# A change to a kernel

A Trainium2 kernel in raw Bass. Each change is traced through the code before it is run; then its result is given, and at the end why.

## The inputs

The reference program's inputs, by name, type and shape:

~~~text
x: float32 [3125, 256]
src: int32 [50000]
dst: int32 [50000]
edge_attr_32: float32 [50000, 32]
L0_gnn_W_down: float32 [64, 256]
L0_gnn_b_down: float32 [64]
L0_gnn_W_time: float32 [64, 32]
L0_gnn_b_time: float32 [64]
L0_gnn_W_fusion: float32 [64, 128]
L0_gnn_b_fusion: float32 [64]
L0_gnn_W_up: float32 [256, 64]
L0_gnn_b_up: float32 [256]
L0_ffn_router_w: float32 [32, 256]
L0_ffn_router_b: float32 [32]
L0_ffn_W1: float32 [32, 256, 64]
L0_ffn_b1: float32 [32, 64]
L0_ffn_W2: float32 [32, 64, 256]
L0_ffn_b2: float32 [32, 256]
~~~

## The kernel

This version passes the check below. Parts that the changes do not touch are left out, as marked.

~~~python
from contextlib import ExitStack
import numpy as np
import concourse.bass as bass
from concourse import mybir
P = 128
NODES, CH, EDGES, ED = 3125, 256, 50000, 32
AD = 64
EXPERTS = 32
NB = -(-NODES // P)
CHUNKS, PAIRS, BATCH = 7, 4, 7
CT = PAIRS * 2 * BATCH
ET = CHUNKS * CT
GRP, GRPS = 4, 5
# ... lines 14 to 17 left out
PER_BANK, SLOT = 7, 72
BANK = 512
XT = NB + EXPERTS - 1
PRE = 5
NG = NB // PRE
assert NB % PRE == 0
RING = 4
EPS = 1e-5
f32, bf16, i32, u32 = mybir.dt.float32, mybir.dt.bfloat16, mybir.dt.int32, mybir.dt.uint32
ALU, ACT = mybir.AluOpType, mybir.ActivationFunctionType
AXX = mybir.AxisListType.X
ds = bass.ds
class Count:
    def __init__(self, eng, sem):
        self.eng, self.sem, self.n = eng, sem, 0
    def after(self, ins):
        ins.then_inc(self.sem, 1)
        self.n = self.n + 1
        self.eng.wait_ge(self.sem, self.n)
    def loop(self, i, start, stop, steps, body):
        n0 = self.n
        self.n = n0 + (i - start) * steps
        base = self.n
        body(i)
        self.n = n0 + (stop - start) * steps
def program(nc, x, src, attr_3, attr_1, wd_t, bd, wt_t, bt, wf_t, bf, wu_t, bu, rw_t, rb, w1, b1, w2, b2, out):
    ctx = ExitStack()
    with ctx:
        def sb(name, shape, dt=f32):
            return ctx.enter_context(nc.sbuf_tensor(name, shape, dt))
        def sem(name):
            return ctx.enter_context(nc.semaphore(name))
# ... lines 50 to 52 left out
        table = sb("table", [1, CHUNKS + 1, P], i32)
        ident = sb("ident", [P, P])
        ones = sb("ones", [P, P])
        before = sb("before", [P, P])
        iota_i = sb("iota_i", [P, P], i32)
        iota = sb("iota", [P, P])
# ... lines 59 to 65 left out
        chunk_base = sb("chunk_base", [P, CHUNKS])
        src_i = sb("src_i", [P, ET], i32)
        tmp_i = sb("tmp_i", [P, ET], i32)
        blk = sb("blk", [P, ET])
# ... lines 70 to 77 left out
        cend = sb("cend", [P, EXPERTS + 1])
        cnt = sb("cnt", [P, EXPERTS])
        nt_i = sb("nt_i", [P, EXPERTS], i32)
        nt = sb("nt", [P, EXPERTS])
        tend = sb("tend", [P, EXPERTS])
        base = sb("base", [P, EXPERTS])
        le = sb("le", [P, EXPERTS])
# ... lines 85 to 87 left out
        idx_ring = sb("idx_ring", [P, 2, BATCH], u32)
        edges_sb = sb("edges_sb", [P, 2, PIECE * ROW])
        node_oh = sb("node_oh", [P, GRPS, GRP * P])
        bt_sb = sb("bt_sb", [1, AD])
        wd_sb = sb("wd_sb", [P, 2, AD])
        bd_sb = sb("bd_sb", [AD, 1])
        wt_sb = sb("wt_sb", [3 * ED + 1, 3 * AD])
        wf_sb = sb("wf_sb", [P, AD])
# ... lines 96 to 103 stand in the diff
        x1n = sb("x1n", [P, NB, CH])
        nrm = sb("nrm", [P, PRE, CH])
        flat_n = x1n[:, :, :].rearrange("p b c -> p (b c)")
        tmean = flat_n[:, 0:NB * AD]
        combT = flat_n[:, NB * AD:NB * (AD + P)]
        mean5 = sb("mean5", [P, PRE, 2 * AD])
        stats = sb("stats", [P, PRE, 6])
        mv5 = sb("mv5", [P, PRE, 2])
        mv = sb("mv", [P, NB, 2])
        rstd = sb("rstd", [P, NB])
# ... lines 114 to 121 stand in the diff
        sums = ctx.enter_context(nc.psum_tensor("sums", [P, 4 * BANK], f32))
        tfp = ctx.enter_context(nc.psum_tensor("tfp", [P, 2 * BANK], f32))
        trp = ctx.enter_context(nc.psum_tensor("trp", [P, BANK], f32))
        mmp = ctx.enter_context(nc.psum_tensor("mmp", [P, BANK], f32))
        banks = [sums[:, k * BANK:(k + 1) * BANK] for k in range(4)]
        tf_p = [tfp[:, h * BANK:(h + 1) * BANK] for h in range(2)]
        HALF = PRE * P // 2
        fused_p = [mmp[0:AD, 0:HALF], trp[0:AD, 0:HALF]]
        up_p = [banks[r % 4][:, 0:CH] for r in range(PRE)]
        lg_p = [b[:, 0:EXPERTS] for b in (*banks, trp[:, :])]
        rt_p = [b[:, 0:2 * P] for b in (*tf_p, mmp)]
        nf_p = banks[0][0:AD, 0:P]
        tok_p = [b[:, 0:2 * P] for b in tf_p]
        hid_p = [b[:, 0:AD] for b in (mmp, trp)]
        hT_p = [b[0:AD, 0:P] for b in banks[2:4]]
        res_p = [b[:, 0:CH] for b in banks[0:2]]
        slots = sums[:, :].rearrange("p (k c) -> p k c", k=4)
        before_p, total_p, table_p = mmp[:, 0:EXPERTS], mmp[:, 64:64 + EXPERTS], mmp[0:1, 128:256]
        consts = sem("consts")
        ones_set = sem("ones_set")
        src_in, x_in, gw_in, mw_in, late_in = sem("src_in"), sem("x_in"), sem("gw_in"), sem("mw_in"), sem("late_in")
        cleared = sem("cleared")
        tok_cleared = sem("tok_cleared")
        wt_zero = sem("wt_zero")
        attr_in = [sem(f"attr_in{h}") for h in range(2)]
        tf_done = [sem(f"tf_done{h}") for h in range(2)]
        ring_ready = [sem(f"ring_ready{h}") for h in range(2)]
        scattered = [sem(f"scattered{h}") for h in range(2)]
        edges_in = [sem(f"edges_in{h}") for h in range(2)]
        oh_ready = [sem(f"oh_ready{r}") for r in range(GRPS)]
        oh_used = [sem(f"oh_used{r}") for r in range(GRPS)]
        dve_step, act_step, pe_step, pool_step = sem("dve_step"), sem("act_step"), sem("pe_step"), sem("pool_step")
        cnt_ready, cnt_sum, off_ready, off_row, table_ready, rows_ready = (
            sem("cnt_ready"), sem("cnt_sum"), sem("off_ready"), sem("off_row"), sem("table_ready"), sem("rows_ready"))
        var_ready, std_ready, xn_ready = sem("var_ready"), sem("std_ready"), sem("xn_ready")
# ... lines 157 to 163 stand in the diff
        tok_loaded = [sem(f"tok_loaded{h}") for h in range(RING)]
        tok_tr, tok_trc, hid_done, hid_ready, ht_done, ht_ready, o_done, o_ready = (
            sem("tok_tr"), sem("tok_trc"), sem("hid_done"), sem("hid_ready"), sem("ht_done"), sem("ht_ready"),
            sem("o_done"), sem("o_ready"))
        stored = [sem(f"stored{h}") for h in range(RING)]
        gathered = [sem(f"gathered{h}") for h in range(5)]
# ... lines 170 to 177 stand in the diff
                  (("dve", nc.vector), ("pool", nc.gpsimd), ("pe", nc.tensor))}
        def expert_steps(eng, step, group=None):
            def steps(t, n=RING):
                values = (group(t),) if group else ()
                for r in range(n):
                    step(t + r, r, *values)
            steps(0)
            steps(RING)
            with eng.Fori(2, XT // RING) as m:
                steps(m * RING)
            steps(XT, 3)
        LATE = 7 + 4 * 3
        block = ctx.enter_context(nc.Block())
        @block.sync
        def _(sp):
            sp.dma_start(src_i[:, :], src.rearrange("(p t) -> p t", p=P)).then_inc(src_in, 16)
            def clear(c, i):
                dst = edges_sorted[:, :].rearrange("(c p j) f -> c p (j f)", c=CHUNKS, p=P)
                sp.dma_start(dst[ds(c, 1), :, i * PIECE * ROW:(i + 1) * PIECE * ROW].rearrange("o p n -> (o p) n"),
                             empty_row[:, :]).then_inc(cleared, 16)
            def attributes(q, first=False):
                for h in range(2):
                    if not first:
                        sp.wait_ge(tf_done[h], q)
                    sp.dma_start(attr_sb[0:3 * ED, h, 0:2 * P], attr_3[:, ds((2 * q + h) * 2 * P, 2 * P)]).then_inc(attr_in[h], 16)
                    sp.dma_start(attr_sb[0:ED, h, 2 * P:3 * P], attr_1[:, ds((2 * q + h) * P, P)]).then_inc(attr_in[h], 16)
            def load_piece(c, i):
                if i == 0:
                    for h in range(2):
                        sp.wait_ge(scattered[h], BATCH * 16 * PAIRS * (c + 1))
                sp.wait_ge(oh_used[-1], 1 + PAIRS * c + i)
                sp.dma_start(edges_sb[:, i % 2, :], edges_sorted[:, :].rearrange("(c p j) f -> c p (j f)", c=CHUNKS, p=P)
                             [ds(c, 1), :, i * PIECE * ROW:(i + 1) * PIECE * ROW].rearrange("o p n -> (o p) n")
                             ).then_inc(edges_in[i % 2], 16)
            attributes(0, first=True)
            sp.wait_ge(wt_zero, 1)
            sp.wait_ge(consts, 1)
            for i in range(PAIRS):
                clear(0, i)
            for k in range(3):
                sp.dma_start(wt_sb[k * ED:(k + 1) * ED, k * AD:(k + 1) * AD], wt_t).then_inc(gw_in, 16)
                sp.dma_start(wt_sb[3 * ED:3 * ED + 1, k * AD:(k + 1) * AD], bt).then_inc(gw_in, 16)
            sp.dma_start(bt_sb[:, :], bt).then_inc(gw_in, 16)
            sp.dma_start(xs[:, :, :], x.rearrange("(b p) c -> p b c", p=P)).then_inc(x_in, 16)
# ... lines 222 to 241 stand in the diff
                        load_piece(s - 1, 0)
                        load_piece(s - 1, 1)
                    elif i < PAIRS - 1:
                        load_piece(s - 1, i + 1)
            def clear_next(s, i):
                if i == 0:
                    sp.wait_ge(cleared, 16 * PAIRS * (s + 1))
                clear(s + 1, i)
            def share(s, i):
                clear_next(s, i)
                if i == 0:
                    n = EXPERTS // 4 * 2 * AD
                    sp.dma_start(w1_sb[:, ds((s - 1) * n, n)], w1[:, ds((s - 1) * n, n)]).then_inc(late_in, 16)
                elif i == 1:
                    n = EXPERTS // 4 * CH
                    sp.dma_start(w2_sb[0:AD, ds((s - 1) * n, n)], w2[:, ds((s - 1) * n, n)]).then_inc(late_in, 16)
                    sp.dma_start(w2_sb[AD:AD + 1, ds((s - 1) * n, n)], b2[:, ds((s - 1) * n, n)]).then_inc(late_in, 16)
                elif i == 2:
                    dst = tok_sorted[:, :].rearrange("(s p k j) c -> s p k (j c)", s=4, p=P, j=2)
                    sp.dma_start(dst[ds(s - 1, 1)].rearrange("o p k n -> (o p) k n"),
                                 zeros[:, :].rearrange("p (o n) -> p o n", o=1).to_broadcast([P, XT // 8, 2 * CH])
                                 ).then_inc(tok_cleared, 16)
            with sp.Fori(1, 5) as s:
# ... lines 265 to 267 left out
            for i in range(PAIRS):
                load_piece(CHUNKS - 1, i)
            sp.wait_ge(tok_scat, 16 * NB)
            def load_tile(t, r, first=False):
                if not first:
                    sp.wait_ge(tok_tr, t - RING + 1)
                sp.dma_start(tok_in[:, r, :], tok_sorted[ds(t * P, P), :]).then_inc(tok_loaded[r], 16)
            for r in range(RING):
                load_tile(r, r, first=True)
            with sp.Fori(1, XT // RING) as m:
                for r in range(RING):
                    load_tile(m * RING + r, r)
            with sp.Fori(0, NODES // P) as b:
                sp.wait_ge(y_ready, b + 1)
                sp.dma_start(out[ds(b * P, P), :], xs[:, ds(b, 1), :].rearrange("p o c -> p (o c)")).then_inc(y_out, 16)
# ... lines 283 to 286 left out
        def _(pool):
# ... lines 288 to 293 left out
            pool.iota(iota_i[:, :], pattern=[[1, P]], base=0, channel_multiplier=0).then_inc(consts, 1)
            pool.iota(part_i[:, :], pattern=[[1, 1]], base=0, channel_multiplier=1).then_inc(consts, 1)
# ... lines 296 to 302 left out
            with pool.Fori(0, CHUNKS) as s:
                pool.wait_ge(cleared, 16 * PAIRS * (s + 1))
                settled(pool)
                with pool.Fori(0, PAIRS) as i:
                    for h in range(2):
                        pool.wait_ge(ring_ready[h], 1 + 3 * (PAIRS * s + i + 1))
# ... lines 309 to 313 left out
            pool.wait_ge(x1n_kept, NB)
            pool.wait_ge(tok_cleared, 64)
            pool.wait_ge(tok_rows, 1)
            for b in range(NB):
                pool.indirect_dma_start(tok_sorted[:, :], bass.IndirectOffsetOnAxis(ap=rows_i[:, b:b + 1].bitcast(u32), axis=0),
                                        x1n[:, b, :], None).then_inc(tok_scat, 16)
            with pool.Fori(0, XT // RING) as m:
                for r in range(RING):
                    pool.wait_ge(o_ready, m * RING + r + 1)
                    settled(pool)
                    pool.dma_start(tok_out[ds((m * RING + r) * P, P), :], tok_res[:, r, :]).then_inc(stored[r], 16)
            for r in range(RING):
                pool.wait_ge(stored[r], 16 * (XT // RING))
            pool.wait_ge(tok_scat, 16 * NB)
            for b in range(NB):
                pool.indirect_dma_start(x1n[:, b, :], None, tok_out[:, :],
                                        bass.IndirectOffsetOnAxis(ap=rows_i[:, b:b + 1].bitcast(u32), axis=0)
                                        ).then_inc(gathered[b // 5], 16)
        @block.scalar
        def _(act):
            def batches(q, first=False):
                for h in range(2):
                    act.wait_ge(tf_done[h], q + 1)
                    if not first:
                        act.wait_ge(scattered[h], BATCH * 16 * q)
                    r = ring[:, h, :].rearrange("p (j f) -> p j f", f=ROW)
                    act.activation(r[:, :, 0:AD], tfp[:, h * BANK:h * BANK + BATCH * AD].rearrange("p (j f) -> p j f", f=AD),
                                   ACT.Relu).then_inc(ring_ready[h], 1)
                    act.activation(r[:, :, ROW - 1], lo[:, ds((2 * q + h) * BATCH, BATCH)], ACT.Copy).then_inc(ring_ready[h], 1)
                    act.activation(idx_ring[:, h, :], rows_i[:, ds((2 * q + h) * BATCH, BATCH)], ACT.Copy
                                   ).then_inc(ring_ready[h], 1)
# ... lines 345 to 347 left out
            def prepare(b):
                act.wait_ge(tr_done, 1 + b + 1)
                act.activation(xT[:, 0, :], trp[:, 0:2 * P], ACT.Copy).then_inc(tr_copied, 1)
                act.wait_ge(nf_done, b + 1)
# ... lines 352 to 372 stand in the diff
                act.activation(combT[AD:P, ds(g * PRE * P, 4 * P)], tf_p[0][AD:P, :], ACT.Copy).then_inc(mt_copied, 1)
                act.activation(combT[AD:P, ds((g * PRE + 4) * P, P)], tf_p[1][AD:P, 0:P], ACT.Copy).then_inc(mt_copied, 1)
            def fused(g):
                act.wait_ge(fu_done, g + 1)
                act.wait_ge(up_done, 1 + PRE * g)
                for k, half in enumerate(fused_p):
                    act.activation(fT[0:AD, k * HALF:(k + 1) * HALF], half, ACT.Relu, bias=bf_sb[:, 0:1]).then_inc(fu_ready, 1)
            means_transposed(0)
            with act.Fori(0, NG - 1) as g:
                fused(g)
# ... lines 383 to 394 stand in the diff
                    act.wait_ge(tok_tr, t + 1)
                    if not (isinstance(t, int) and t < 2):
                        act.wait_ge(hid_done, t - 1)
                    act.activation(xT[:, h, :], tok_p[h], ACT.Copy).then_inc(tok_trc, 1)
                j = t - 2
                if not (isinstance(t, int) and (j < 0 or j >= XT)):
# ... lines 401 to 407 stand in the diff
            st = Count(dve, dve_step)
            V = nc.vector
            dve.wait_ge(consts, 3)
            V.memset(wt_sb[:, :], 0.0).then_inc(wt_zero, 1)
            V.memset(ones[:, :], 1.0).then_inc(dve_step, 1)
            V.memset(attr_sb[3 * ED:3 * ED + 1, :, :], 1.0).then_inc(dve_step, 1)
            V.memset(ring[:, :, :].rearrange("p h (j f) -> p h j f", f=ROW)[:, :, :, AD], 1.0).then_inc(dve_step, 1)
            V.memset(fT[AD:AD + 1, :], 1.0).then_inc(dve_step, 1)
            V.memset(epsb[:, :], EPS).then_inc(dve_step, 1)
            V.memset(cend[:, 0:1], 0.0).then_inc(dve_step, 1)
            V.memset(slot_w[:, :], float(SLOT)).then_inc(dve_step, 1)
            V.tensor_copy(iota[:, :], iota_i[:, :]).then_inc(dve_step, 1)
            V.tensor_copy(part[:, :], part_i[:, :]).then_inc(dve_step, 1)
            st.n = 9
            dve.wait_ge(dve_step, st.n)
# ... lines 423 to 428 stand in the diff
            st.after(V.tensor_scalar(tmp_i[:, :], src_i[:, :], P - 1, None, ALU.bitwise_and))
            st.after(V.tensor_copy(lo[:, :], tmp_i[:, :]))
            flat = lambda a: a.rearrange("p b t -> p (b t)")
            def ranking(key, n, w, c, row_of, weight, last, table_out):
                oh = flat(onehot[:, :, :])[:, 0:w * n].rearrange("p (b t) -> p b t", t=n)
                cu = flat(cum[:, :, :])[:, 0:w * n].rearrange("p (b t) -> p b t", t=n)
                def count():
                    st.after(V.tensor_tensor(oh, key.rearrange("p (o t) -> p o t", o=1).to_broadcast([P, w, n]),
                                             iota[:, 0:w].rearrange("p (b o) -> p b o", o=1).to_broadcast([P, w, n]),
                                             ALU.is_equal))
                    st.after(V.tensor_tensor_scan(flat(cu), ones[:, 0:1].to_broadcast([P, w * n]), flat(oh), 0.0,
                                                  ALU.mult, ALU.add))
                    st.after(V.tensor_copy(cend[:, 1:w + 1], cu[:, :, n - 1]))
                    V.tensor_tensor(cnt[:, 0:w], cend[:, 1:w + 1], cend[:, 0:w], ALU.subtract).then_inc(cnt_ready, 1)
                def place():
                    dve.wait_ge(cnt_sum, c + 1)
                    st.after(V.tensor_scalar(nt_i[:, 0:w], total_p[:, 0:w], float(P - 1), None, ALU.add))
                    st.after(V.tensor_scalar(nt_i[:, 0:w], nt_i[:, 0:w], 7, None, ALU.logical_shift_right))
                    st.after(V.tensor_copy(nt[:, 0:w], nt_i[:, 0:w]))
                    st.after(V.tensor_tensor_scan(tend[:, 0:w], ones[:, 0:1].to_broadcast([P, w]), nt[:, 0:w], 0.0,
                                                  ALU.mult, ALU.add))
                    st.after(V.tensor_tensor(base[:, 0:w], tend[:, 0:w], nt[:, 0:w], ALU.subtract))
                    st.after(V.scalar_tensor_tensor(base[:, 0:w], base[:, 0:w], float(P), before_p[:, 0:w], ALU.mult, ALU.add))
                    st.after(V.scalar_tensor_tensor(base[:, 0:w], base[:, 0:w], -1.0, cend[:, 0:w], ALU.add, ALU.subtract))
                    st.after(V.tensor_scalar(le[:, 0:w], tend[:, 0:w], part[:, 0:1], None, ALU.is_le))
                    st.after(V.tensor_tensor(le[:, 0:w], le[:, 0:w], weight, ALU.mult))
                    V.reduce_sum(off[:, :], le[:, 0:w], axis=AXX).then_inc(off_ready, 1)
                    st.after(V.tensor_tensor(cu, cu, base[:, 0:w].rearrange("p (b o) -> p b o", o=1).to_broadcast([P, w, n]),
                                             ALU.add))
                    st.after(V.tensor_tensor(cu, cu, oh, ALU.mult))
                    st.after(V.reduce_sum(pos[:, 0:n], cu.rearrange("p b t -> p t b"), axis=AXX))
                    row_of()
                def tabulate():
                    dve.wait_ge(off_row, c + 1)
                    V.tensor_scalar(table_out, table_p, last, None, ALU.min).then_inc(table_ready, 1)
                return count, place, tabulate
            def rank_edges(c):
                def rows():
# ... lines 467 to 471 left out
                    V.tensor_tensor(rows_i[:, ds(c * CT, CT)], pos[:, 0:CT], chunk_base[:, ds(c, 1)].to_broadcast([P, CT]),
                                    ALU.add).then_inc(rows_ready, 1)
# ... lines 474 to 483 left out
            def block_stats(b, r):
                settled(dve)
                V.bn_stats(stats[:, r, :], xs[:, ds(b, 1), :].rearrange("p o c -> p (o c)")).then_inc(dve_step, 1)
            def group_stats(g):
# ... lines 488 to 494 left out
                V.tensor_copy(mv[:, ds(PRE * g, PRE), :], mv5[:, :, :]).then_inc(var_ready, 1)
# ... lines 496 to 503 left out
            def normed(to, b, ready):
                xb = xs[:, ds(b, 1), :].rearrange("p o c -> p (o c)")
                V.tensor_scalar(to, xb, mv[:, ds(b, 1), 0], rstd[:, ds(b, 1)], ALU.subtract, ALU.mult).then_inc(ready, 1)
# ... lines 507 to 516 left out
            def node_onehots(c, i):
                n = PAIRS * c + i
                dve.wait_ge(edges_in[i % 2], 16 * (PAIRS // 2 * c + i // 2 + 1))
                for r in range(GRPS):
                    dve.wait_ge(oh_used[r], 2 + n)
                    rows = edges_sb[:, i % 2, r * GRP * ROW:(r + 1) * GRP * ROW].rearrange("p (j f) -> p j f", f=ROW)
                    V.tensor_tensor(node_oh[:, r, :].rearrange("p (j n) -> p j n", n=P),
                                    rows[:, :, ROW - 1:ROW].to_broadcast([P, GRP, P]),
                                    iota[:, :].rearrange("p (o n) -> p o n", o=1).to_broadcast([P, GRP, P]),
                                    ALU.is_equal).then_inc(oh_ready[r], 1)
# ... lines 527 to 537 left out
            for r in range(GRPS):
                dve.wait_ge(oh_used[r], 2 + PAIRS * CHUNKS)
            dve.wait_ge(nf_ready, 1 + NB)
            for k in range(4):
                a, z = k * PER_BANK, min(NB, (k + 1) * PER_BANK)
                sl = slots[:, k, 0:(z - a) * SLOT].rearrange("p (b f) -> p b f", f=SLOT)
                st.after(V.tensor_scalar(rcount[:, a:z], sl[:, :, AD], 1.0, None, ALU.max))
            st.after(V.reciprocal(rcount[:, :], rcount[:, :]))
            for k in range(4):
                a, z = k * PER_BANK, min(NB, (k + 1) * PER_BANK)
                sl = slots[:, k, 0:(z - a) * SLOT].rearrange("p (b f) -> p b f", f=SLOT)
                st.after(V.tensor_tensor(tmean[:, a * AD:z * AD].rearrange("p (b f) -> p b f", f=AD), sl[:, :, 0:AD],
                                         rcount[:, a:z].rearrange("p (b o) -> p b o", o=1).to_broadcast([P, z - a, AD]),
                                         ALU.mult))
            def means(g):
                dve.wait_ge(mt_done, 1 + g)
                V.tensor_copy(mean5[:, :, AD:2 * AD], tmean[:, ds(g * PRE * AD, PRE * AD)].rearrange("p (b f) -> p b f", f=AD)
                              ).then_inc(mean_ready, 1)
            def add_group(g):
                for r in range(PRE):
                    b = PRE * g + r
                    xb = xs[:, ds(b, 1), :].rearrange("p o c -> p (o c)")
                    dve.wait_ge(up_done, 1 + b + 1)
                    V.tensor_tensor(xb, xb, up_p[r], ALU.add).then_inc(x1_ready, 1)
# ... lines 562 to 565 left out
            with dve.Fori(0, NB // PRE - 1) as g:
                def step(g):
                    means(g + 1)
                    add_group(g)
                st.loop(g, 0, NB // PRE - 1, 2 * PRE, step)
            add_group(NB // PRE - 1)
            dve.wait_ge(std_ready, 2)
            st.after(V.reciprocal(rstd[:, :], rstd[:, :]))
            def norms(g):
                dve.wait_ge(rt_done, 1 + PRE * g)
                for r in range(PRE):
# ... lines 577 to 621 stand in the diff
        @block.tensor
        def _(pe):
            T = nc.tensor
            def rank_sums(c, w):
                pe.wait_ge(cnt_ready, c + 1)
                T.matmul(before_p[:, 0:w], before[:, :], cnt[:, 0:w], start=True, stop=True)
                T.matmul(total_p[:, 0:w], ones[:, :], cnt[:, 0:w], start=True, stop=True).then_inc(cnt_sum, 1)
            def rank_row(c):
                pe.wait_ge(off_ready, c + 1)
                T.matmul(table_p, off[:, 0:1], ident[:, :], start=True, stop=True).then_inc(off_row, 1)
            def time_features(q):
                for h in range(2):
                    pe.wait_ge(attr_in[h], 32 * (q + 1))
                    pe.wait_ge(ring_ready[h], 1 + 3 * q)
                    for a in range(2):
                        T.matmul(tf_p[h][:, a * 3 * AD:(a + 1) * 3 * AD], attr_sb[:, h, a * P:(a + 1) * P], wt_sb[:, :],
                                 start=True, stop=True)
                    last = T.matmul(tf_p[h][:, 6 * AD:7 * AD], attr_sb[0:ED, h, 2 * P:3 * P], wt_sb[0:ED, 0:AD],
                                    start=True, stop=False)
                    last = T.matmul(tf_p[h][:, 6 * AD:7 * AD], ones[0:1, :], bt_sb[:, :], start=False, stop=True)
                    last.then_inc(tf_done[h], 1)
            def reduce_piece(c, i):
                pe.wait_ge(edges_in[i % 2], 16 * (PAIRS // 2 * c + i // 2 + 1))
                for r in range(GRPS):
                    t0 = i * PIECE + r * GRP
                    _, place = nc.values_load_multi_w_load_instructions(
                        table[0:1, ds(c, 1), t0:t0 + GRP].rearrange("a o t -> a (o t)"), engines=[mybir.EngineType.PE],
                        min_val=0, max_val=3 * BANK + 4 * SLOT,
                        skip_runtime_bounds_check_because="a sum of slot widths up to the spare slot")
                    pe.wait_ge(oh_ready[r], c * PAIRS + i + 1)
                    for j in range(GRP):
                        a = (r * GRP + j) * ROW
                        last = T.matmul(sums[:, ds(place[j], AD + 1)], node_oh[:, r, j * P:(j + 1) * P],
                                        edges_sb[:, i % 2, a:a + AD + 1], start=False, stop=True, skip_group_check=True)
                    last.then_inc(oh_used[r], 1)
            pe.wait_ge(consts, 5)
            pe.wait_ge(ones_set, 1)
            pe.wait_ge(gw_in, 16 * 7)
            rank_sums(0, NB)
            rank_row(0)
# ... lines 662 to 667 stand in the diff
                    last = T.transpose(to[:, k * P:(k + 1) * P], nrm[:, r, k * P:(k + 1) * P], ident[:, :])
                last.then_inc(done, 1)
            def prepare(b, r):
                pe.wait_ge(xn_ready, b + 1)
                pe.wait_ge(tr_copied, 1 + b)
                transpose_norm(r, trp, xn_ready, tr_done)
                pe.wait_ge(tr_copied, 1 + b + 1)
                pe.wait_ge(nf_ready, 1 + b)
# ... lines 676 to 695 stand in the diff
                        rank_row(s + 1)
                    reduce_piece(s - 1, i)
                    if i == 0 and ranks:
                        rank_sums(s + 1, NB)
            with pe.Fori(1, CHUNKS - 1) as s:
                stage(s)
            stage(CHUNKS - 1, ranks=False)
            pe.wait_ge(table_ready, CHUNKS)
            for i in range(PAIRS):
                reduce_piece(CHUNKS - 1, i)
            pe.wait_ge(late_in, 16 * LATE)
            def mean_rows(g):
                pe.wait_ge(mean_ready, g + 1)
                for r in range(PRE):
                    to = tf_p[r // 4][:, r % 4 * P:(r % 4 + 1) * P]
                    last = T.transpose(to, mean5[:, r, :], ident[:, :])
                last.then_inc(mt_done, 1)
            def fuse(g):
                pe.wait_ge(mt_copied, 2 * g + 2)
                pe.wait_ge(fu_ready, 1 + 2 * g)
                for k in range(2):
                    last = T.matmul(fused_p[k], wf_sb[:, :], combT[:, ds(g * (PRE * P) + k * HALF, HALF)], start=True, stop=True)
                last.then_inc(fu_done, 1)
            def up(g):
                pe.wait_ge(fu_ready, 1 + 2 * g + 2)
                for r in range(PRE):
                    if r in (0, 4):
                        pe.wait_ge(x1_ready, 1 + PRE * g + r // 4)
                    T.matmul(up_p[r], fT[:, r * P:(r + 1) * P], wu_sb[:, :], start=True, stop=True).then_inc(up_done, 1)
            mean_rows(0)
            with pe.Fori(0, NG - 1) as g:
# ... lines 727 to 729 left out
            fuse(NG - 1)
            up(NG - 1)
            pe.wait_ge(x1_ready, 1 + NB)
            def norm_rows(b, r):
                pe.wait_ge(x1n_ready, b + 1)
# ... lines 735 to 755 stand in the diff
            def tile_experts(t):
                fixed = isinstance(t, int)
                first = max(0, t - 3) if fixed else t - 3
                n = min(6, XT - first) if fixed and t >= XT else 6
                _, e = nc.values_load_multi_w_load_instructions(
                    table[0:1, CHUNKS, ds(first, n)], engines=[mybir.EngineType.PE], min_val=0, max_val=EXPERTS - 1,
                    skip_runtime_bounds_check_because="clamped to the last expert")
                lead = t - first if fixed else 3
                return {k - lead: v for k, v in enumerate(e)}
            def step(t, r, expert):
                fixed = isinstance(t, int)
                h, o = r % 2, (r + 1) % 2
                if not (fixed and t >= XT):
                    pe.wait_ge(tok_loaded[r], 4 * (t - r) + 16)
                    if not (fixed and t < 2):
                        pe.wait_ge(tok_trc, t - 1)
                    for k in range(2):
                        last = T.transpose(tok_p[h][:, k * P:(k + 1) * P], tok_in[:, r, k * P:(k + 1) * P], ident[:, :])
                    last.then_inc(tok_tr, 1)
                j = t - 1
                if not (fixed and (j < 0 or j >= XT)):
                    e = expert[r - 1]
                    pe.wait_ge(tok_trc, j + 1)
# ... lines 779 to 787 stand in the diff
                    if not (fixed and j < 2):
                        pe.wait_ge(ht_ready, j - 1)
                    settled(pe)
                    T.transpose(hT_p[h], hid[:, h, :], ident[:, :]).then_inc(ht_done, 1)
                j = t - 3
                if not (fixed and (j < 0 or j >= XT)):
                    e = expert[r - 3]
                    pe.wait_ge(ht_ready, j + 1)
                    if not (fixed and j < 2):
                        pe.wait_ge(o_ready, j - 1)
                    T.matmul(res_p[o], fT[:, o * P:(o + 1) * P], w2_sb[:, ds(e * CH, CH)], start=True, stop=True
                             ).then_inc(o_done, 1)
            expert_steps(pe, step, tile_experts)
_ARGS = ["x", "src", "attr_3", "attr_1", "wd_t", "bd", "wt_t", "bt", "wf_t", "bf", "wu_t", "bu", "rw_t", "rb", "w1", "b1", "w2", "b2"]
def kernel(**inputs):
# ... lines 803 to 815 left out
    arrays = {
        "x": x, "src": src,
        "attr_3": attr_3, "attr_1": attr_1,
        "wd_t": c(a["L0_gnn_W_down"].T), "bd": a["L0_gnn_b_down"].reshape(AD, 1),
        "wt_t": c(a["L0_gnn_W_time"].T), "bt": a["L0_gnn_b_time"].reshape(1, AD),
        "wf_t": c(a["L0_gnn_W_fusion"].T), "bf": a["L0_gnn_b_fusion"].reshape(AD, 1),
        "wu_t": c(a["L0_gnn_W_up"].T), "bu": a["L0_gnn_b_up"].reshape(1, CH),
        "rw_t": c(a["L0_ffn_router_w"].T), "rb": a["L0_ffn_router_b"].reshape(1, EXPERTS),
        "w1": c(a["L0_ffn_W1"].reshape(EXPERTS, 2, P, AD).transpose(2, 0, 1, 3)).reshape(P, EXPERTS * 2 * AD),
# ... lines 825 to 837 left out
~~~

## The check

Each version is built for the chip and then run in the instruction-level simulator with its race detector on. The run must end, and the outputs must be finite and agree with the reference within bounds. A version can fail by a data race, a semaphore race, a deadlock, NaN or inf, wrong values, a read of memory that it has not written, or a refusal by the build. The simulator fills memory that was never written with NaN and refuses most reads of bytes that still belong to an earlier tile.

## Change 1, to the kernel above

~~~diff
--- before.py
+++ after.py
@@ -96,8 +96,8 @@
         bf_sb = sb("bf_sb", [AD, 1])
         wu_sb = sb("wu_sb", [AD + 1, CH])
         rw_sb = sb("rw_sb", [P, 2, EXPERTS])
-        rb_sb = sb("rb_sb", [1, EXPERTS])
-        b1_sb = sb("b1_sb", [1, EXPERTS * AD])
+        rb_sb = sb("rb_sb", [P, EXPERTS])
+        b1_sb = sb("b1_sb", [P, EXPERTS * AD])
         w1_sb = sb("w1_sb", [P, EXPERTS * 2 * AD])
         w2_sb = sb("w2_sb", [AD + 1, EXPERTS * CH])
         xs = sb("xs", [P, NB, CH])
@@ -114,8 +114,9 @@
         rcount = sb("rcount", [P, NB])
         xT = sb("xT", [P, 3, 2 * P])
         fT = sb("fT", [AD + 1, PRE * P])
-        top = sb("top", [P, PRE, 8])
-        topi = sb("topi", [P, PRE, 8], u32)
+        logits_sb = sb("logits_sb", [P, NB, EXPERTS])
+        top = sb("top", [P, NB])
+        from_last = sb("from_last", [P, EXPERTS])
         hid = sb("hid", [P, 2, AD])
         tok_in = sb("tok_in", [P, RING, CH])
         tok_res = sb("tok_res", [P, RING, CH])
@@ -157,7 +158,7 @@
         tr_done, tr_copied, nf_done, nf_ready = sem("tr_done"), sem("tr_copied"), sem("nf_done"), sem("nf_ready")
         mean_ready, mt_done, mt_copied, fu_done, fu_ready, up_done, x1_ready = (
             sem("mean_ready"), sem("mt_done"), sem("mt_copied"), sem("fu_done"), sem("fu_ready"), sem("up_done"), sem("x1_ready"))
-        chosen, x1n_kept = sem("chosen"), sem("x1n_kept")
+        x1n_kept = sem("x1n_kept")
         x1n_ready, rt_done, rt_copied, lg_done, lg_used = (
             sem("x1n_ready"), sem("rt_done"), sem("rt_copied"), sem("lg_done"), sem("lg_used"))
         tok_rows, tok_scat = sem("tok_rows"), sem("tok_scat")
@@ -170,8 +171,8 @@
         y_ready = sem("y_ready")
         y_out = sem("y_out")
         started = {f: 1 for f in (*ring_ready, tr_copied, nf_ready, tr_done, fu_ready, x1_ready, up_done,
-                                  mt_done, rt_copied, lg_used, rt_done)}
-        started |= {f: 2 for f in (*oh_used, lg_done)}
+                                  mt_done, rt_copied, rt_done)}
+        started |= {f: 2 for f in (*oh_used, lg_done)} | {lg_used: PRE}
         def settled(eng):
             eng.sem_inc(passed[eng.engine], 1)
         passed = {eng.engine: sem(f"passed_{name}") for name, eng in
@@ -222,20 +223,20 @@
             sp.dma_start(wd_sb[:, :, :], wd_t.rearrange("(k p) n -> p k n", p=P)).then_inc(mw_in, 16)
             sp.dma_start(bd_sb[:, :], bd).then_inc(mw_in, 16)
             sp.wait_ge(cleared, 16 * PAIRS)
-            clear(1, 0)
-            for i in range(1, PAIRS):
-                attributes(i)
+            for i in range(PAIRS):
+                attributes(i + 1)
                 clear(1, i)
             sp.dma_start(wf_sb[:, :], wf_t).then_inc(late_in, 16)
             sp.dma_start(bf_sb[:, :], bf).then_inc(late_in, 16)
             sp.dma_start(wu_sb[0:AD, :], wu_t).then_inc(late_in, 16)
             sp.dma_start(wu_sb[AD:AD + 1, :], bu).then_inc(late_in, 16)
             sp.dma_start(rw_sb[:, :, :], rw_t.rearrange("(k p) n -> p k n", p=P)).then_inc(late_in, 16)
-            sp.dma_start(rb_sb[:, :], rb).then_inc(late_in, 16)
-            sp.dma_start(b1_sb[:, :], b1).then_inc(late_in, 16)
+            sp.dma_start(rb_sb[:, :], rb.to_broadcast([P, EXPERTS])).then_inc(late_in, 16)
+            sp.dma_start(b1_sb[:, :], b1.to_broadcast([P, EXPERTS * AD])).then_inc(late_in, 16)
             def stage(s, ahead=None):
                 for i in range(PAIRS):
-                    attributes(PAIRS * s + i)
+                    if ahead or i < PAIRS - 1:
+                        attributes(PAIRS * s + i + 1)
                     if ahead:
                         ahead(s, i)
                     if i == 0:
@@ -352,21 +353,28 @@
                 act.activation(combT[0:AD, ds(b * P, P)], nf_p, ACT.Relu, bias=bd_sb[:, 0:1]).then_inc(nf_ready, 1)
             act.wait_ge(ones_set, 1)
             act.wait_ge(rows_ready, 1)
+            def prepare_group(g):
+                for r in range(PRE):
+                    prepare(g * PRE + r)
             batches(0, first=True)
+            batches(1)
             stdev(1)
             act.wait_ge(mw_in, 32)
-            for r in range(PRE):
-                prepare(r)
-            with act.Fori(1, PAIRS) as i:
+            prepare_group(0)
+            with act.Fori(2, PAIRS) as i:
                 batches(i)
-                for r in range(PRE):
-                    prepare(i * PRE + r)
-            for b in range(PAIRS * PRE, NB):
-                prepare(b)
-            with act.Fori(1, CHUNKS) as s:
-                act.wait_ge(rows_ready, s + 1)
-                with act.Fori(0, PAIRS) as i:
-                    batches(PAIRS * s + i)
+                prepare_group(i - 1)
+            prepare_group(3)
+            act.wait_ge(rows_ready, 2)
+            batches(PAIRS)
+            prepare_group(4)
+            with act.Fori(1, CHUNKS - 1) as s:
+                with act.Fori(0, PAIRS - 1) as i:
+                    batches(PAIRS * s + i + 1)
+                act.wait_ge(rows_ready, s + 2)
+                batches(PAIRS * (s + 1))
+            with act.Fori(PAIRS * (CHUNKS - 1) + 1, PAIRS * CHUNKS) as q:
+                batches(q)
             act.wait_ge(late_in, 16 * LATE)
             def means_transposed(g):
                 act.wait_ge(mt_done, 1 + g + 1)
@@ -383,12 +391,22 @@
                 means_transposed(g + 1)
             fused(NG - 1)
             stdev(2)
-            with act.Fori(0, NG) as g:
-                for r in range(PRE):
-                    b = PRE * g + r
-                    act.wait_ge(rt_done, 1 + b + 1)
-                    act.wait_ge(lg_done, 1 + b)
-                    act.activation(xT[:, r % 3, :], rt_p[r % 3], ACT.Copy).then_inc(rt_copied, 1)
+            def norm_rows(b, r):
+                act.wait_ge(rt_done, 1 + b + 1)
+                act.wait_ge(lg_done, 1 + b)
+                act.activation(xT[:, r % 3, :], rt_p[r % 3], ACT.Copy).then_inc(rt_copied, 1)
+            def keep_logits(b, r):
+                act.wait_ge(lg_done, 2 + b + 1)
+                act.activation(logits_sb[:, ds(b, 1), :].rearrange("p o e -> p (o e)"), lg_p[r], ACT.Copy).then_inc(lg_used, 1)
+            norm_rows(0, 0)
+            with act.Fori(0, NG - 1) as g:
+                for r in range(PRE):
+                    norm_rows(PRE * g + r + 1, (r + 1) % PRE)
+                    keep_logits(PRE * g + r, r)
+            for r in range(PRE):
+                if r < PRE - 1:
+                    norm_rows(NB - PRE + r + 1, r + 1)
+                keep_logits(NB - PRE + r, r)
             def step(t, r):
                 h = r % 2
                 if not (isinstance(t, int) and t >= XT):
@@ -401,7 +419,7 @@
                     act.wait_ge(ht_done, j + 1)
                     if not (isinstance(t, int) and j < 2):
                         act.wait_ge(o_done, j - 1)
-                    act.activation(fT[0:AD, h * P:(h + 1) * P], hT_p[h], ACT.Copy).then_inc(ht_ready, 1)
+                    act.activation(fT[0:AD, h * P:(h + 1) * P], hT_p[h], ACT.Relu).then_inc(ht_ready, 1)
             expert_steps(act, step)
         @block.vector
         def _(dve):
@@ -423,6 +441,7 @@
             V.memset(slot_w[:, PER_BANK - 1:NB:PER_BANK], float(BANK - (PER_BANK - 1) * SLOT)).then_inc(ones_set, 1)
             dve.wait_ge(ones_set, 1)
             V.memset(mean5[:, :, :], 0.0).then_inc(ones_set, 1)
+            V.tensor_scalar(from_last[:, :], iota[:, 0:EXPERTS], -1.0, float(EXPERTS), ALU.mult, ALU.add).then_inc(ones_set, 1)
             dve.wait_ge(src_in, 16)
             st.after(V.tensor_scalar(tmp_i[:, :], src_i[:, :], 7, None, ALU.logical_shift_right))
             st.after(V.tensor_copy(blk[:, :], tmp_i[:, :]))
@@ -577,45 +596,51 @@
                     normed(nrm[:, r, :], PRE * g + r, x1n_ready)
                 for r in range(PRE):
                     normed(x1n[:, ds(PRE * g + r, 1), :].rearrange("p o c -> p (o c)"), PRE * g + r, x1n_kept)
-            def choose(g):
-                for r in range(PRE):
-                    b = PRE * g + r
-                    dve.wait_ge(lg_done, 2 + b + 1)
-                    lg = lg_p[r]
-                    settled(dve)
-                    st.after(V.max(top[:, r, :], lg))
-                    settled(dve)
-                    V.max_index(topi[:, r, :], top[:, r, :], lg).then_inc(lg_used, 1)
-                dve.wait_ge(lg_used, 1 + PRE * (g + 1))
-                V.tensor_copy(blk[:, ds(PRE * g, PRE)], topi[:, :, 0]).then_inc(chosen, 1)
             norms(0)
-            with dve.Fori(0, NB // PRE - 1) as g:
-                def both(g):
-                    norms(g + 1)
-                    choose(g)
-                st.loop(g, 0, NB // PRE - 1, PRE, both)
-            choose(NB // PRE - 1)
-            dve.wait_ge(chosen, NB // PRE)
+            with dve.Fori(1, NG) as g:
+                norms(g)
+            dve.wait_ge(lg_used, PRE + NB)
+            st.after(V.tensor_tensor(logits_sb[:, :, :], logits_sb[:, :, :],
+                                     rb_sb[:, :].rearrange("p (o e) -> p o e", o=1).to_broadcast([P, NB, EXPERTS]), ALU.add))
+            st.after(V.reduce_max(top[:, :], logits_sb[:, :, :], axis=AXX))
+            st.after(V.tensor_tensor(logits_sb[:, :, :], logits_sb[:, :, :],
+                                     top[:, :].rearrange("p (b o) -> p b o", o=1).to_broadcast([P, NB, EXPERTS]), ALU.is_equal))
+            st.after(V.tensor_tensor(logits_sb[:, :, :], logits_sb[:, :, :],
+                                     from_last[:, :].rearrange("p (o e) -> p o e", o=1).to_broadcast([P, NB, EXPERTS]), ALU.mult))
+            st.after(V.reduce_max(top[:, :], logits_sb[:, :, :], axis=AXX))
+            st.after(V.tensor_scalar(blk[:, 0:NB], top[:, :], -1.0, float(EXPERTS), ALU.mult, ALU.add))
             def rows():
                 V.tensor_copy(rows_i[:, 0:NB], pos[:, 0:NB]).then_inc(tok_rows, 1)
             for part_of_it in ranking(blk[:, 0:NB], NB, EXPERTS, CHUNKS, rows, ones[:, 0:EXPERTS], float(EXPERTS - 1),
                                       table[0:1, CHUNKS, :]):
                 part_of_it()
-            def step(t, r):
+            dve.wait_ge(late_in, 16 * LATE)
+            dve.wait_ge(table_ready, CHUNKS + 1)
+            def tile_expert(t):
+                fixed = isinstance(t, int)
+                first = max(0, t - 1) if fixed else t - 1
+                n = min(RING, XT - first) if fixed else RING
+                _, e = nc.values_load_multi_w_load_instructions(
+                    table[0:1, CHUNKS, ds(first, n)], engines=[mybir.EngineType.DVE], min_val=0, max_val=EXPERTS - 1,
+                    skip_runtime_bounds_check_because="clamped to the last expert")
+                lead = t - first if fixed else 1
+                return {k - lead: v for k, v in enumerate(e)}
+            def step(t, r, expert):
                 fixed = isinstance(t, int)
                 j = t - 1
                 if not (fixed and (j < 0 or j >= XT)):
                     dve.wait_ge(hid_done, j + 1)
                     if not (fixed and j < 2):
                         dve.wait_ge(ht_done, j - 1)
-                    V.tensor_scalar(hid[:, (r + 1) % 2, :], hid_p[(r + 1) % 2], 0.0, None, ALU.max).then_inc(hid_ready, 1)
+                    V.tensor_tensor(hid[:, (r + 1) % 2, :], hid_p[(r + 1) % 2], b1_sb[:, ds(expert[r - 1] * AD, AD)], ALU.add
+                                    ).then_inc(hid_ready, 1)
                 j, r = t - 3, (r + 1) % RING
                 if not (fixed and (j < 0 or j >= XT)):
                     dve.wait_ge(o_done, j + 1)
                     if not (fixed and j < RING):
                         dve.wait_ge(stored[r], 4 * (j - r))
                     V.tensor_scalar(tok_res[:, r, :], res_p[r % 2], 0.0, None, ALU.max).then_inc(o_ready, 1)
-            expert_steps(dve, step)
+            expert_steps(dve, step, tile_expert)
             for b in range(NB):
                 dve.wait_ge(gathered[b // 5], 16 * 5)
                 V.tensor_tensor(xs[:, b, :], xs[:, b, :], x1n[:, b, :], ALU.add).then_inc(y_ready, 1)
@@ -662,6 +687,7 @@
             time_features(0)
             rank_sums(1, NB)
             rank_row(1)
+            time_features(1)
             pe.wait_ge(mw_in, 32)
             def transpose_norm(r, to, ready, done):
                 for k in range(2):
@@ -676,20 +702,23 @@
                 for k in range(2):
                     last = T.matmul(nf_p, wd_sb[:, k, :], xT[:, 0, k * P:(k + 1) * P], start=(k == 0), stop=(k == 1))
                 last.then_inc(nf_done, 1)
-            for r in range(PRE):
-                prepare(r, r)
-            with pe.Fori(1, PAIRS) as i:
-                time_features(i)
-                for r in range(PRE):
-                    prepare(i * PRE + r, r)
-            for b in range(PAIRS * PRE, NB):
-                prepare(b, b % PRE)
+            def prepare_group(g):
+                for r in range(PRE):
+                    prepare(g * PRE + r, r)
+            time_features(2)
+            prepare_group(0)
+            with pe.Fori(1, PAIRS - 1) as i:
+                time_features(i + 2)
+                prepare_group(i)
+            prepare_group(3)
+            prepare_group(4)
             pe.wait_ge(nf_ready, 1 + NB)
             for k in range(4):
                 T.matmul(slots[:, k, :], zrow[:, 0:P], zrow, start=True, stop=True)
             def stage(s, ranks=True):
                 for i in range(PAIRS):
-                    time_features(s * PAIRS + i)
+                    if ranks or i < PAIRS - 1:
+                        time_features(s * PAIRS + i + 1)
                     if i == 0:
                         pe.wait_ge(table_ready, s)
                     if i == 2 and ranks:
@@ -735,21 +764,21 @@
                 if not (isinstance(b, int) and b == 0):
                     pe.wait_ge(rt_copied, b)
                 transpose_norm(r, rt_p[r % 3], x1n_ready, rt_done)
-            def logits(b, r, g):
+            def logits(b, r):
                 pe.wait_ge(rt_copied, 1 + b + 1)
-                pe.wait_ge(lg_used, 1 + PRE * g)
+                pe.wait_ge(lg_used, b + 1)
                 for k in range(2):
-                    T.matmul(lg_p[r], xT[:, r % 3, k * P:(k + 1) * P], rw_sb[:, k, :], start=(k == 0), stop=False)
-                T.matmul(lg_p[r], ones[0:1, :], rb_sb[:, :], start=False, stop=True).then_inc(lg_done, 1)
+                    last = T.matmul(lg_p[r], xT[:, r % 3, k * P:(k + 1) * P], rw_sb[:, k, :], start=(k == 0), stop=(k == 1))
+                last.then_inc(lg_done, 1)
             norm_rows(0, 0)
             with pe.Fori(0, NG - 1) as g:
                 for r in range(PRE):
                     norm_rows(PRE * g + r + 1, (r + 1) % PRE)
-                    logits(PRE * g + r, r, g)
+                    logits(PRE * g + r, r)
             for r in range(PRE):
                 if r < PRE - 1:
                     norm_rows(NB - PRE + r + 1, r + 1)
-                logits(NB - PRE + r, r, NG - 1)
+                logits(NB - PRE + r, r)
             rank_sums(CHUNKS, EXPERTS)
             rank_row(CHUNKS)
             pe.wait_ge(table_ready, CHUNKS + 1)
@@ -779,9 +808,9 @@
                     if not (fixed and j < 2):
                         pe.wait_ge(hid_ready, j - 1)
                     for k in range(2):
-                        T.matmul(hid_p[o], xT[:, o, k * P:(k + 1) * P], w1_sb[:, ds(e * (2 * AD) + k * AD, AD)],
-                                 start=(k == 0), stop=False)
-                    T.matmul(hid_p[o], ones[0:1, :], b1_sb[:, ds(e * AD, AD)], start=False, stop=True).then_inc(hid_done, 1)
+                        last = T.matmul(hid_p[o], xT[:, o, k * P:(k + 1) * P], w1_sb[:, ds(e * (2 * AD) + k * AD, AD)],
+                                 start=(k == 0), stop=(k == 1))
+                    last.then_inc(hid_done, 1)
                 j = t - 2
                 if not (fixed and (j < 0 or j >= XT)):
                     pe.wait_ge(hid_ready, j + 1)
~~~

### Trace

1. Hunks in order.
- `rb_sb`, `b1_sb` grow from 1 to 128 partitions.
- `top`/`topi` become `logits_sb [P,25,32]`, `top [P,25]` and `from_last [P,32]`.
- Semaphore `chosen` is dropped; `lg_used` starts at PRE = 5.
- Sync issues `attributes` one pair earlier and broadcasts rb and b1.
- ACT reorders `batches`/`prepare`, adds `keep_logits` (reads `lg_p`), and applies Relu on the `hT_p` copy.
- DVE writes `from_last`, replaces `choose` with six whole-tile operations, loads experts into registers and adds b1 to `hid_p`.
- PE runs `time_features` ahead, waits `lg_used` per block, and loses both bias matmuls.

2. Does each pair q = 0..27 occur once per engine?
- Sync: 0; 1..4 from `attributes(i + 1)`; the stages give 4s+1..4s+4, and stage 6 stops at 25, 26, 27. The lines calling stage after share are partly left out.
- PE: 0, 1, 2; the loop `Fori(1, PAIRS - 1)` gives 3, 4; stages 1 to 5 give 5..24; the last gives 25..27.
- ACT: 0, 1; 2, 3; 4; s=1 gives 5, 6, 7, 8; s=5 gives 21..24; then 25..27.
All three agree at 28.

3. Do the new orders deadlock at the start? PE tf(2) needs `ring_ready` 7, so ACT batches(1). That needs `tf_done` 2 and `scattered` 112, from pair 0. ACT runs batches(1) before prepare_group(0), and PE runs tf(2) before its own. In PE's i=1 trip, tf(3) needs batches(2), which ACT places before group 1. In i=2, tf(4) needs batches(3), placed before group 2. ACT batches(4) needs `tf_done` 5, already given, and sits before group 4, which PE reaches without more pairs. These waits point backwards.

4. ACT now runs batches(1) before `stdev(1)`, and PE reaches tf(1) only after `rank_row(1)`. If DVE awaited `std_ready` before ranking chunk 1, that would be a cycle. The DVE lines ordering these are left out, so this stays an unseen residual and is not counted as a finding. `rows_ready` 2 is simpler: `rows` follows `off_ready` inside `place`, and PE has passed rank_row(1) before any prepare.

5. Middle stage, s=3. PE i=0 runs tf(13), needing batches(12), hence `rows_ready` 4. Ranking 3 got its sums and row on PE in stage 2 (`rank_sums(s + 1, NB)` at i=0, `rank_row(s + 1)` at i=2), before this. Sync attributes(13) waits `tf_done` 13, meaning tf(12), PE's stage 2 i=3. `load_piece(2, 0)` waits for all of chunk 2, ending at q=11. In stage 3 i=3, sync attributes(16) waits tf(15), at PE i=2, needing reduce_piece(2,1), whose load sync issued at i=0. No cycle appears.

6. Can tf(q+1) overwrite `tfp`, or attributes(q+1) overwrite `attr_sb`, early? `pe.wait_ge(ring_ready[h], 1 + 3 * q)` covers all three ACT increments of the previous pair, and `sp.wait_ge(tf_done[h], q)` covers the attribute buffer. Chunk 1 indices are guarded: `rows_ready` 2 precedes batches(4), and s+2 precedes batches(4(s+1)); s=5 awaits 7.

7. Logit banks. PE logits(0) waits 1 with the count at 5. Block 5, reusing bank 0, waits 6, which needs keep_logits(0). Block 24 waits 25, so keep(19) is done. ACT keep(b) waits `lg_done` 2+b+1, so the two matmuls have ended. ACT norm_rows(5) writes xT slot 0, last read by logits(3); `lg_done` 6 means logits 0..3 done. The order "norm_rows b+1, then block b" matches on PE and ACT, so neither waits on the other's later work. `choose` no longer throttles DVE; `norms(g)` still waits `rt_done` 1+5g before rewriting `nrm`.

8. DVE waits `lg_used` PRE + NB = 30 = 5 + 25, so all of `logits_sb` is written. Is `rb_sb` loaded? DVE's own `late_in` wait stands later, but ACT waits `late_in` 16*19 before means_transposed, hence before any keep_logits increment; the order is transitive. LATE keeps its count: 7 plus 12.

9. `from_last` is incremented on `ones_set` with no DVE wait on value 3 shown. The Trainium skill's vector page warns that same-engine reads after writes can be stale between consecutive operations, and says a semaphore or an intervening operation removes it. Here hundreds of operations and many `st.after` waits intervene on a queue that the PSUM page calls strict FIFO. Its input `iota` was awaited with `dve_step` 9. Other `ones_set` waits ask for 1, met by the first memset. Small doubt remains about the detector.

10. Argmax: logits plus bias, maximum, equality gives 1 at maxima, times 32-e, maximum gives the lowest tied e, then 32 minus that. Integers are exact, so `blk` holds the expert. Each operation is an `st.after`, so in-place reuse is ordered; removed loop steps leave `st.n` consistent because `norms` never touches `dve_step`.

11. Expert registers on DVE. t=0: first 0, keys 0..3; r=0 has j=-1 and is skipped. t=4: first 3, keys -1..2, exactly r-1. Loop m=2: first 7, same keys. t=56: n = min(4, 1), key -1, used for j=55; r=1 and r=2 skip the lookup. The table row is written by DVE itself and awaited by `dve.wait_ge(table_ready, CHUNKS + 1)`; `late_in` covers b1. The lookup precedes the reassignment of r.

12. Operands: `hid_p` is the sole PSUM input beside SBUF `b1_sb`, legal for VectorE. Relu after the transpose equals Relu before it, and row AD of `fT` is untouched. The matmul groups now start at k=0 and stop at k=1. The trp and sums banks reused by the experts were last read by keep_logits; `lg_used` 30, then `cnt_ready`, orders PE after it. Both DRAM broadcasts only repeat a source, which the DMA page allows. Space grows by about 3 KiB, since one-partition tiles already reserve their bytes everywhere.

13. Weighing: no fault is established. Residual risks are the hidden DVE order around `std_ready` and the unawaited `from_last`. The riskiest new access is ACT's read of `lg_p` against PE's rewrite, closed by `pe.wait_ge(lg_used, b + 1)`. The forecast is a pass.

Verdict before the run: it passes the check (chance of passing: 78 in 100).

### Result

The version passed the check.

## Why change 1 passed

A near version read memory that it had not written, or went out of bounds:

~~~text
RuntimeError: Attempt to read data for sbuf tensor table (id: 6) accessed memory that's uninitialized
~~~

From that version to this one:

~~~diff
--- before.py
+++ after.py
@@ -616,4 +616,5 @@
                 part_of_it()
             dve.wait_ge(late_in, 16 * LATE)
+            dve.wait_ge(table_ready, CHUNKS + 1)
             def tile_expert(t):
                 fixed = isinstance(t, int)
~~~

The easiest break is DVE's new read of `table`. `tile_expert` loads expert numbers from `table[0:1, CHUNKS, ds(first, n)]` into registers with `engines=[mybir.EngineType.DVE]`. That row is written by DVE's own `V.tensor_scalar(table_out, table_p, last, None, ALU.min).then_inc(table_ready, 1)` in `tabulate`, the last thing before the expert code, and that write is not an `st.after`, so nothing in it makes DVE wait. Before this change only PE read the row, behind its own `pe.wait_ge(table_ready, CHUNKS + 1)`.

The line that holds it is `dve.wait_ge(table_ready, CHUNKS + 1)`: eight rankings, 0 to 7, each add one, so 8 means row 7 has been written. The near version differs by that one line, and its message names `table` as uninitialized: the load met row 7 before the write had completed. Its remaining `dve.wait_ge(late_in, 16 * LATE)` was already satisfied by then and orders nothing here.

The rule comes from the message and the code, and the vector page agrees: program order on the Vector engine does not make a same-engine read after write safe, and a semaphore wait does. That page measures data operations; it does not measure register loads.

The trace in hindsight. Step 11 decided it: it names the DVE-written row and the line "awaited by `dve.wait_ge(table_ready, CHUNKS + 1)`". Step 13 instead ranks ACT's read of `lg_p` as the riskiest new access; the near run shows that the `table` load was exposed too; no run without the `lg_used` wait is shown to compare.

Step 10's "Each operation is an `st.after`" holds for the six operations after the `lg_used` wait. Step 7's `lg_used` 25 for block 24 gives keep(19), correct with a start of 5. Step 11's keys recount correctly: first 3 at t=4, n=1 at t=56 with XT = 56.

Step 4 rested on left-out DVE lines; the pass settles that no deadlock arises around `std_ready`. Step 9's doubt over `from_last` is settled for the detector, not for the chip.

To carry over. When a change makes an engine load registers from an on-chip row that the same engine has just written, check that a wait that covers that write (on its own semaphore count, say) or an explicit drain stands between the two.
